# A change to a kernel

A Trainium2 kernel in Tile. Each change is traced through the code before it is run; then its result is given, and at the end why.

## The inputs

From the reference program:

~~~python
kernel_name = 'mk_conv_preact_d2_conv_nhwc128_61e03d'
~~~

The reference program's inputs, by name, type and shape:

~~~text
x: float32 [32, 56, 56, 128]
L0_conv_rpb_table: float32 [169, 4]
L0_conv_w_qkv: float32 [384, 128]
L0_conv_w_proj: float32 [128, 128]
L0_conv_b_proj: float32 [128]
L1_conv_w0: float32 [128, 128, 32]
L1_conv_w1: float32 [128, 128, 32]
L1_conv_W1: float32 [128, 512]
L1_conv_b1: float32 [512]
L1_conv_W2: float32 [512, 128]
L1_conv_b2: float32 [128]
~~~

## The kernel

This version passes the check below. Parts that the changes do not touch are left out, as marked.

~~~python
from contextlib import ExitStack
import numpy as np
import concourse.bass as bass
import concourse.tile as tile
from concourse import mybir
from concourse.masks import make_identity
from concourse._compat import with_exitstack
F32 = mybir.dt.float32
AF = mybir.ActivationFunctionType
ALU = mybir.AluOpType
AX = mybir.AxisListType
P = 128
S = 56
C = 128
WS = 7
SS = 3
SE = S + SS
NH = 4
HD = C // NH
WT = WS * WS
NWR = S // WS
RT = WS * S
NT = S * S
NM = 32
FF = 512
NF = FF // P
TC = 2 * S
NCH = NT // TC
NG = NT // (8 * S)
GT = 8 * S
NL = 4 * S
JP = 64
HB = 512
HALVES = (slice(0, P // 2), slice(P // 2, P))
SQRT_S = float(np.sqrt(float(S)))
QS = HD ** (-0.5)
FF_GROUPS = (HB, HB, HB, HB, HB, 320, 256)
FF_AT = (8, 9, 10, 12, 13, 14, 15)
KB = 32
CONV_BEGIN = NWR + 3
# ... lines 41 to 61 left out
):
    nc = tc.nc
    NB = x.shape[0]
    const = ctx.enter_context(tc.tile_pool(name="const", bufs=1))
    big = ctx.enter_context(tc.tile_pool(name="big", bufs=1))
    work = ctx.enter_context(tc.tile_pool(name="work", bufs=2))
    small = ctx.enter_context(tc.tile_pool(name="small", bufs=2))
    psum = ctx.enter_context(tc.tile_pool(name="psum", bufs=2, space=bass.MemoryType.PSUM))
    dram = ctx.enter_context(tc.tile_pool(name="dram", bufs=2, space=bass.MemoryType.DRAM))
    def bank(tag, bufs):
        return psum.tile([P, HB], F32, tag=tag, name=tag, bufs=bufs)
    def attn_bank():
        return bank("pa", 4)
    def conv_bank():
        return bank("pc", 4)
    def chunks_of(t, b, n0, n1):
        tok = t[b].rearrange("h w c -> (h w) c")
        wrap = (S - SS) // 2
        if n0 < wrap:
            e = min(n1, wrap)
            part = tok[SS * S + n0 * TC : SS * S + e * TC].rearrange("(n p) c -> p n c", p=TC)
            yield n0, e, slice(0, TC), part
        if n0 <= wrap < n1:
            yield wrap, wrap + 1, slice(0, S), t[b, S - 1].unsqueeze(1)
            yield wrap, wrap + 1, slice(S, TC), t[b, 0].unsqueeze(1)
        if n1 > wrap + 1:
            a = max(n0, wrap + 1)
            t0 = (2 * a + SS) % S * S
            part = tok[t0 : t0 + (n1 - a) * TC].rearrange("(n p) c -> p n c", p=TC)
            yield a, n1, slice(0, TC), part
    def halved(dst, lhsT, rhs, start=True, stop=True):
        for p in range(0, dst.shape[0], P // 2):
            ps = slice(p, min(p + P // 2, dst.shape[0]))
            nc.tensor.matmul(dst[ps], lhsT=lhsT[:, ps], rhs=rhs, start=start, stop=stop)
    def load_part(t, b, k):
        h = NCH // 2
        for a, e, p, src in chunks_of(x, b, k * h, (k + 1) * h):
            nc.sync.dma_start(t[p, a:e], src)
    def load_image(b, parts=2):
        t = big.tile([TC, NCH, C], F32, tag="xl", name="xl", bufs=2)
        for k in range(parts):
            load_part(t, b, k)
        return t
    xls = {0: load_image(0)}
    FIRST = ("gavg", "wqkv", "bproj")
    def const_load(shape, src, name):
        t = const.tile(shape, F32, tag=name, name=name)
        (nc.scalar if name in FIRST else nc.sync).dma_start(t, src)
        return t
    ident = const.tile([P, P], F32, tag="ident", name="ident")
    make_identity(nc, ident)
    ident_x = const.tile([TC, 2, SE], F32, tag="ident_x", name="ident_x")
    for r in range(2):
        nc.vector.tensor_copy(ident_x[:, r, :S], ident[:TC, r * S : (r + 1) * S])
        nc.vector.tensor_copy(ident_x[:, r, S:], ident[:TC, r * S : r * S + SS])
    gavg = const_load([P, P], group_avg, "gavg")
    wqkv = const_load([P, 3 * C], w_qkv_t, "wqkv")
    wproj = const_load([P, C], w_proj_t, "wproj")
    bproj = const_load([TC, C], b_proj.partition_broadcast(TC), "bproj")
    rpb = work.tile([P, 4, C], F32, tag="zT", name="rpb").rearrange("p n c -> p (n c)")
    rpb = rpb[:, : NH * WT].rearrange("p (h y x) -> p h y x", h=NH, y=WS)
    nc.vector.memset(rpb, 0.0)
    span = 2 * WS - 1
    with nc.allow_non_contiguous_dma(reason="relative position bias, once"):
        cols = work.tile([P, 4, C], F32, tag="zT", name="rpb_cols").rearrange("p n c -> p (n c)")
        cols = cols[:WS, : NH * span * WS].rearrange("p (h y x) -> p h y x", h=NH, y=span)
        for ix in range(WS):
            src = bass.AP(
                rpb_rev.tensor, rpb_rev.offset + WS - 1 - ix, [[span, NH * span], [1, WS]]
            )
            (nc.scalar if ix % 2 else nc.sync).dma_start(
# ... lines 133 to 139 left out
    mask_sb = work.tile([P, 4, C], F32, tag="res", name="mask").rearrange("p n c -> p (n c)")
# ... lines 141 to 143 left out
        rows = slice(hh * JP, hh * JP + WT)
        for k, src in enumerate((shift_mask[:, 0, 0:WT], shift_mask[:, 2, JP : JP + WT])):
            nc.sync.dma_start(mask_sb[rows, :, k], src.rearrange("r p j -> p r j"))
    NP = NWR // 2
    bm = const.tile([P, 2, 2, NP, 2, WT], F32, tag="bm", name="bm")
    nc.gpsimd.memset(bm, 0.0)
    rpb_f = rpb.rearrange("p (t u) y x -> p t u (y x)", u=2)
    def bias_and_mask(engine, r, t, half):
        rows = slice(half * JP, half * JP + WT)
        for k, p0, p1 in ((0, 0, NP - half), (1, NP - half, NP)):
            for p in range(p0, p1):
                engine.tensor_tensor(
                    bm[rows, r, t, p],
                    rpb_f[rows, t],
                    mask_sb[rows, r, k].unsqueeze(1).to_broadcast([WT, 2, WT]),
                    ALU.add,
                )
    for t in range(2):
        for half in range(2):
            bias_and_mask(nc.vector, 0, t, half)
    dct_w = const_load([TC, 2 * NM], dct, "dct_w")
    dct_h = const.tile([TC, 2 * NM], F32, tag="dct_h", name="dct_h")
# ... lines 166 to 168 left out
    idctw = const.tile([P, 2 * S], F32, tag="idctw", name="idctw")
    idcth = const.tile([P, S, 2], F32, tag="idcth", name="idcth")
    def back_weights(li):
        if li == 0:
            nc.gpsimd.memset(idctw, 0.0)
            nc.gpsimd.memset(idcth, 0.0)
        with nc.allow_non_contiguous_dma(reason="constant, once"):
            for blk in range(4 * li, 4 * li + 4):
                ls = slice(blk * NM // 2, (blk + 1) * NM // 2)
                modes = slice(blk // 2 * NM + blk % 2, (blk // 2 + 1) * NM, 2)
                nc.sync.dma_start(idctw[ls], idct_w[modes, li * 2 * S : (li + 1) * 2 * S])
                src = idct_h.rearrange("p (h r) -> p h r", r=4)[modes, :, 2 * li : 2 * li + 2]
                nc.sync.dma_start(idcth[ls, : S - SS], src[:, SS:])
                nc.sync.dma_start(idcth[ls, S - SS :], src[:, :SS])
    w1sb = const.tile([P, NM, C], F32, tag="w1sb", name="w1sb")
    w0sb = const.tile([P, NM, C], F32, tag="w0sb", name="w0sb")
    def mix_weights(k):
        dst, src = ((w1sb, w1), (w0sb, w0))[k // 4]
        m = slice(k % 4 * NM // 4, (k % 4 + 1) * NM // 4)
        nc.gpsimd.memset(dst[:, m.start, :1], 0.0)
        nc.sync.dma_start(dst[:, m], src[:, m])
    wff1 = const.tile([P, FF], F32, tag="wff1", name="wff1")
    b1sb = const.tile([P, NF], F32, tag="b1sb", name="b1sb")
    wff2 = const.tile([P, NF, C], F32, tag="wff2", name="wff2")
    b2sb = const.tile([P, C], F32, tag="b2sb", name="b2sb")
    def ff_weights():
        nc.sync.dma_start(wff1, W1)
        nc.sync.dma_start(b1sb, b1.rearrange("(f p) -> p f", p=P))
        nc.sync.dma_start(wff2, W2.rearrange("(f p) o -> p f o", p=P))
        nc.sync.dma_start(b2sb, b2.partition_broadcast(P))
    mhalf = const.tile([P, 1], F32, tag="mhalf", name="mhalf")
    nc.gpsimd.memset(mhalf, -0.5)
    gmean = const.tile([TC, P], F32, tag="gmean", name="gmean")
    nc.gpsimd.memset(gmean, 1.0 / (4 * NT))
    k_sb = big.tile([P, 2, NWR, WT], F32, tag="k", name="k")
    heads = const.tile([P, 2], F32, tag="heads", name="heads")
    nc.vector.memset(heads, 0.0)
    for h in range(NH):
        nc.vector.memset(heads[h * HD : (h + 1) * HD, h % 2 : h % 2 + 1], 1.0)
    q_sb = big.tile([P, RT + JP - WT], F32, tag="q", name="q")
    nc.gpsimd.memset(q_sb, 0.0)
    v_sb = [big.tile([P, NP, C], F32, tag=f"v{i}", name=f"v{i}") for i in range(3)]
    a_sb = [big.tile([P, NH, NP, WT], F32, tag=f"a{i}", name=f"a{i}") for i in range(2)]
    own_sb = big.tile([P, 2, NH * NP, KB], F32, tag="own_blocks", name="own_blocks")
    off_sb = big.tile([P, 2, NH * NP, KB], F32, tag="off_blocks", name="off_blocks")
    nc.gpsimd.memset(own_sb, 0.0)
    nc.gpsimd.memset(off_sb, 0.0)
    class Image:
        pass
    def image_begin(b):
        im = Image()
        im.b = b
        im.half = b not in xls
        im.x = load_image(b, 1) if im.half else xls.pop(b)
        im.xw, im.eT = {}, {}
        im.st = small.tile([P, NWR, 6], F32, tag="st0", name="st0", bufs=2)
        im.part = small.tile([TC, 2, C // 4, NWR], F32, tag="part", name="part", bufs=1)
        im.scr = dram.tile([S, S, C], F32, tag="scr", name="scr", bufs=2)
        return im
    def image_groups(im, i):
        pt = [conv_bank() if i % 4 else attn_bank() for _ in range(2)]
        pts = [
            p[:, : n * S].rearrange("p (j r s) -> p j r s", r=n, s=WS) for p, n in zip(pt, (8, 6))
        ]
        for c in range(7):
            nc.tensor.transpose(
                pts[c // 4][:, :, 2 * (c % 4) : 2 * (c % 4) + 2],
                im.x[:, WS * i // 2 + c],
                ident_x[:, :, SS:].rearrange("p r (j s) -> p j r s", s=WS),
            )
        for k in range(2):
            im.xw[i + k] = big.tile([P, RT + JP - WT], F32, tag="xw", name="xw", bufs=10)
            nc.gpsimd.memset(im.xw[i + k][:, RT:], 0.0)
            xw = im.xw[i + k][:, :RT]
            dst = xw.rearrange("p (j r s) -> p j r s", r=WS, s=WS)
            if k:
                nc.scalar.copy(dst[:, :, 0], pts[0][:, :, WS])
                nc.scalar.copy(
                    dst[:, :, 1:].rearrange("p j r s -> p j (r s)"),
                    pts[1].rearrange("p j r s -> p j (r s)"),
                )
            else:
                nc.scalar.copy(
                    dst.rearrange("p j r s -> p j (r s)"),
                    pts[0][:, :, :WS].rearrange("p j r s -> p j (r s)"),
                )
            nc.vector.bn_stats(im.st[:, i + k], xw)
        if im.b > 1:
            image_bias(im, i)
    def image_bias(im, i):
        n0, n1 = WS * i // 2, WS * (i + 2) // 2
        for a, e in ((n0, n0 + 4), (n0 + 4, n1)):
            piece = im.x[:, a:e]
            nc.gpsimd.tensor_tensor(
                piece, piece, bproj.unsqueeze(1).to_broadcast([TC, e - a, C]), ALU.add
            )
    stat = const.tile([P, C // 4], F32, tag="stat", name="stat")
    nc.vector.memset(stat, 0.0)
    def image_norm(im):
        GR = C // 16
        def average(out, src):
            sums = small.tile([P, GR], F32, tag="gsums", name="gsums", bufs=2)
            nc.vector.tensor_reduce(
                sums, src.rearrange("p (g c) -> p g c", c=4), axis=AX.X, op=ALU.add
            )
            nc.vector.tensor_scalar(
                out.rearrange("p (g c) -> p g c", c=4),
                sums.unsqueeze(2).to_broadcast([P, GR, 4]),
                0.25,
                None,
                ALU.mult,
            )
        yield
        nc.vector.bn_aggr(stat[:, 0:2], im.st)
        turned = small.tile([P, 32], F32, tag="turned", name="turned", bufs=2)
        nc.vector.transpose(turned, stat)
        mean = small.tile([P, 2, 32], F32, tag="gmeans", name="gmeans", bufs=2)
        average(mean[:, 0], turned)
        nc.vector.tensor_tensor(turned, turned, mean[:, 0], ALU.subtract)
        nc.vector.tensor_tensor(turned, turned, turned, ALU.mult)
        average(mean[:, 1], turned)
        back = small.tile([P, 2, 32], F32, tag="back", name="back", bufs=2)
        nc.vector.transpose(
            back.rearrange("p k c -> p (k c)"), mean.rearrange("p k c -> p (k c)")
        )
        gm = back[:, 0, 0:1]
        nc.vector.tensor_scalar(im.xw[0][:, RT : RT + 1], gm, -1.0, None, ALU.mult)
        ve = small.tile([P, 1], F32, tag="ve", name="ve")
        nc.vector.scalar_tensor_tensor(
            out=ve, in0=back[:, 0, 1:2], scalar=1e-5, in1=back[:, 1, 0:1], op0=ALU.add, op1=ALU.add
        )
        rstd = small.tile([P, 1], F32, tag="rstd0", name="rstd0")
        nc.gpsimd.tensor_tensor(rstd, ve, mhalf, ALU.pow)
        im.w = work.tile([P, 3 * C], F32, tag="wn", name="wn")
        im.bias = small.tile([P, 5], F32, tag="bqkv", name="bqkv")
        yield
        nb = small.tile([P, 1], F32, tag="nb0", name="nb0")
        nc.vector.scalar_tensor_tensor(
            out=nb, in0=gm, scalar=-1.0, in1=rstd, op0=ALU.mult, op1=ALU.mult
        )
        nc.scalar.mul(im.w, wqkv, rstd)
        yield
        pb = attn_bank()
        halved(pb[:, 0:1], wqkv[:, 2 * C :], nb)
        nc.vector.tensor_copy(im.bias[:, 2:3], pb[:, 0:1])
        yield
    def attn_qk(im, i, first):
        n = RT if i else RT + 1
        q, src = q_sb, im.xw[i][:, :n]
        pq = attn_bank()
        halved(pq[:, :n], im.w[:, 0:C], src)
        if i == 0:
            nc.scalar.mul(im.bias[:, 0:1], pq[:, RT:n], QS)
        nc.scalar.activation(
            q[:, :RT], pq[:, :RT], AF.Identity, bias=im.bias[:, 0:1], scale=QS
        )
        pk = attn_bank()
        halved(pk[:, :n], im.w[:, C : 2 * C], src)
        if i == 0:
            for u in range(2):
                nc.scalar.mul(im.bias[:, 3 + u : 4 + u], pk[:, RT:n], heads[:, u : u + 1])
        pk3 = pk[:, :RT].rearrange("p (w j) -> p w j", j=WT)
        nc.scalar.activation(
            k_sb[:, 0], pk3, AF.Identity, bias=im.bias[:, 3:4], scale=heads[:, 0:1]
        )
        if first:
            nc.scalar.activation(
                k_sb[:, 1], pk3, AF.Identity, bias=im.bias[:, 4:5], scale=heads[:, 1:2]
            )
        else:
            nc.vector.tensor_scalar(
                k_sb[:, 1], pk3, heads[:, 1:2], im.bias[:, 4:5], ALU.mult, ALU.add
            )
    def attn_v(im, i, r):
        pv = attn_bank()
        for w in range(NWR):
            hs = HALVES[w % 2]
            j = w // 2
            nc.tensor.matmul(
                pv[hs, j * C : (j + 1) * C],
                lhsT=im.xw[i][:, w * WT : w * WT + JP],
                rhs=im.w[:, 2 * C : 3 * C],
                start=True,
                stop=True,
            )
        nc.scalar.copy(v_sb[r % 3].rearrange("j p c -> j (p c)"), pv)
    def attn_scores(im, i, r):
        q, a = q_sb, a_sb[r % 2]
        ps = [attn_bank(), attn_bank()]
        for pr in range(NP):
            for hp in range(2):
                cs = HALVES[hp]
                for e in range(2):
                    w = 2 * pr + e
                    nc.tensor.matmul(
                        ps[hp][HALVES[e], pr * 2 * WT : (pr + 1) * 2 * WT],
                        lhsT=q[cs, w * WT : w * WT + JP],
# ... lines 366 to 376 left out
    def attn_max(r):
        a3 = a_sb[r % 2].rearrange("p t w j -> p (t w) j")
        mx = small.tile([P, 2 * NWR], F32, tag="mx", name="mx")
        nc.vector.tensor_reduce(mx, a3, axis=AX.X, op=ALU.max)
        nc.gpsimd.tensor_tensor(
            a3, a3, mx.unsqueeze(2).to_broadcast([P, 2 * NWR, WT]), ALU.subtract
        )
    def attn_exp(r):
        a2 = a_sb[r % 2].rearrange("p t w j -> p (t w j)")
        nc.scalar.activation(a2, a2, AF.Exp)
    def attn_divide(r, turn):
        a3 = a_sb[r % 2].rearrange("p t w j -> p (t w) j")
        sm = small.tile([P, 2 * NWR], F32, tag="sm", name="sm")
        nc.vector.tensor_reduce(sm, a3, axis=AX.X, op=ALU.add)
        rs = small.tile([P, 2 * NWR], F32, tag="rs", name="rs")
        nc.vector.reciprocal(rs, sm)
        turn()
        for dst in (off_sb, own_sb):
            for k, (j0, n) in enumerate(((0, KB), (KB, WT - KB))):
                nc.gpsimd.tensor_tensor(
                    dst[:, k, :, :n],
                    a3[:, :, j0 : j0 + n],
                    rs.unsqueeze(2).to_broadcast([P, 2 * NWR, n]),
                    ALU.mult,
                )
        for p in range(0, P, JP):
            lo, hi = slice(p, p + KB), slice(p + KB, p + JP)
            nc.sync.dma_start(own_sb[lo, 1], off_sb[hi, 0])
            nc.sync.dma_start(own_sb[hi, 0], off_sb[lo, 1])
    def attn_transpose(im, i):
        eT = work.tile([P, NH * NP, JP], F32, tag="eT", name="eT")
        nc.vector.transpose(eT.rearrange("p t (k j) -> p k t j", k=2), own_sb)
        im.eT[i] = eT
    def attn_values(im, i, r):
        v = v_sb[r % 3]
        po = [attn_bank(), attn_bank()]
        HALF = RT // 2
        po4 = [p[:, :HALF].rearrange("p (r n s) -> p n r s", r=WS, s=WS) for p in po]
        eT = im.eT.pop(i)
        for pr in range(NP):
            for h in range(NH):
                for u in range(2):
                    ks = slice(u * JP, u * JP + WT)
                    nc.tensor.matmul(
                        po4[u][h * HD : (h + 1) * HD, pr],
                        lhsT=v[ks, pr, h * HD : (h + 1) * HD],
                        rhs=eT[ks, h * NP + pr, :WT],
                        start=True,
                        stop=True,
                    )
        if i % 2 == 0:
            im.oT = work.tile([P, 2 * RT], F32, tag="oT", name="oT")
        oT = im.oT
        oTr = oT[:, i % 2 * RT : (i % 2 + 1) * RT].rearrange("p (r x) -> p r x", x=S)
        for u in range(2):
            src = po[u][:, :HALF].rearrange("p (r f x) -> p r f x", r=WS, f=NP)
            n = NP - u
            dst = bass.AP(
                oTr.tensor,
                oTr[:, :, SS + u * WS :].offset,
                [oTr.ap[0], [S, WS], [2 * WS, n], [1, WS]],
            )
            parts = [(dst, src[:, :, :n])]
            if u:
                parts += [
                    (oTr[:, :, S - WS + SS :], src[:, :, n, : WS - SS]),
                    (oTr[:, :, 0:SS], src[:, :, n, WS - SS :]),
                ]
            for d, f in parts:
                if u:
                    nc.vector.tensor_scalar(d, f, im.bias[:, 2:3], None, ALU.add)
                else:
                    nc.scalar.activation(d, f, AF.Identity, bias=im.bias[:, 2:3])
    def attn_project(im, i):
        oT = im.oT
        n0, n1 = WS * i // 2, WS * (i + 1) // 2
        base = i // 2 * WS
        pp = attn_bank()
        for n in range(n0, n1):
            halved(
                pp[:TC, (n - n0) * C : (n - n0 + 1) * C],
                oT[:, (n - base) * TC : (n - base + 1) * TC],
                wproj,
            )
        piece = im.x[:, n0:n1]
        nc.vector.tensor_tensor(
            piece,
            pp[:TC, : (n1 - n0) * C].rearrange("p (n c) -> p n c", c=C),
            piece,
            ALU.add,
        )
        nc.sync.dma_start(
            im.scr[2 * n0 : 2 * n1].rearrange("(n r) w c -> (r w) n c", r=2), piece
        )
    def attn_sums(im, i):
        n0, n1 = WS * i // 2, WS * (i + 1) // 2
        piece = im.x[:, n0:n1]
        nc.vector.tensor_reduce(
            im.part[:, 0, :, i],
            piece.rearrange("p n (g c) -> p g n c", c=4),
            axis=AX.XY,
            op=ALU.add,
        )
        yield
        sq = work.tile([P, 4, C], F32, tag="z", name="sq", bufs=3)[:TC, : n1 - n0]
        nc.scalar.activation(sq, piece, AF.Square)
        nc.vector.tensor_reduce(
            im.part[:, 1, :, i],
            sq.rearrange("p n (g c) -> p g n c", c=4),
            axis=AX.XY,
            op=ALU.add,
        )
        yield
    def fourier_stats(im):
        tot = small.tile([TC, 2, C // 4], F32, tag="tot", name="tot")
        nc.vector.tensor_reduce(
            tot.rearrange("p k g -> p (k g)"),
            im.part.rearrange("p k g i -> p (k g) i")[:, :, : NWR - 1],
            axis=AX.X,
            op=ALU.add,
        )
        yield
        pg = attn_bank()
        rows = (tot, im.part[:, :, :, NWR - 1])
        for k, t in enumerate(rows):
            t = t.rearrange("p k g -> p (k g)")
            halved(pg[:, : C // 2], gmean, t, start=(k == 0), stop=(k == 1))
        own = small.tile([P, 2, C // 4], F32, tag="own", name="own", bufs=1)
        nc.vector.scalar_tensor_tensor(
            out=own,
            in0=pg[:, : C // 2].rearrange("p (k g) -> p k g", k=2),
            scalar=4.0,
            in1=gavg.rearrange("p (g c) -> p g c", c=4)[:, :, 0]
            .unsqueeze(1)
            .to_broadcast([P, 2, C // 4]),
            op0=ALU.mult,
            op1=ALU.mult,
        )
        ms = small.tile([P, 2], F32, tag="ms", name="ms")
        nc.vector.tensor_reduce(ms, own, axis=AX.X, op=ALU.add)
        nm2 = small.tile([P, 1], F32, tag="nm2", name="nm2")
        nc.vector.scalar_tensor_tensor(
            out=nm2, in0=ms[:, 0:1], scalar=-1.0, in1=ms[:, 0:1], op0=ALU.mult, op1=ALU.mult
        )
        ve = small.tile([P, 1], F32, tag="ve1", name="ve1")
        nc.vector.scalar_tensor_tensor(
            out=ve, in0=nm2, scalar=1e-5, in1=ms[:, 1:2], op0=ALU.add, op1=ALU.add
        )
        rstd = small.tile([P, 1], F32, tag="rstd1", name="rstd1")
        nc.gpsimd.tensor_tensor(rstd, ve, mhalf, ALU.pow)
        shift = small.tile([P, 1], F32, tag="shift", name="shift")
        nc.vector.scalar_tensor_tensor(
            out=shift, in0=ms[:, 0:1], scalar=-SQRT_S, in1=rstd, op0=ALU.mult, op1=ALU.mult
        )
        im.rstd, im.shift = rstd, shift
        im.zT, im.zscr = {}, {}
        yield
    CH = 7
    def transform(im, width, g):
        if g == 0:
            y = big.tile([P, NM * S + JP - S], F32, tag="y", name="y", bufs=2)
            nc.gpsimd.memset(y[:, NM * S :], 0.0)
            if width:
                im.yw = y
            else:
                im.yh = y
        y = im.yw if width else im.yh
        if width:
            tok = im.x[:, CH * g : CH * (g + 1)]
        else:
            tok = im.cols.pop(g)
        dct_sb = dct_w if width else dct_h
        py = conv_bank()
        for c in range(CH):
            for hs in HALVES:
                nc.tensor.matmul(
                    py[hs, c * 2 * NM : (c + 1) * 2 * NM],
                    lhsT=tok[:, c, hs],
                    rhs=dct_sb,
                    start=True,
                    stop=True,
                )
        y = y[:, : NM * S].rearrange("p (k s) -> p k s", s=S)
        nc.scalar.mul(
            y[:, :, 2 * CH * g : 2 * CH * (g + 1)].rearrange("p k (n r) -> p k n r", r=2),
            py[:, : 2 * CH * NM].rearrange("p (n k r) -> p k n r", k=NM, r=2),
            im.rstd,
        )
        if g == NCH // CH - 1:
            nc.scalar.activation(y[:, 0], y[:, 0], AF.Identity, bias=im.shift)
    def load_columns(im, g):
        t = work.tile([TC, CH, C], F32, tag="htok", name="htok", bufs=2)
        src = im.scr.rearrange("h (n r) c -> r h n c", r=2)
        for r in range(2):
            nc.sync.dma_start(t[r * S : (r + 1) * S], src[r, :, CH * g : CH * (g + 1)])
        im.cols[g] = t
    def mix(im, width, g):
        y, wmix = (im.yw, w0sb) if width else (im.yh, w1sb)
        if g == 0:
            im.zscr[width] = dram.tile([S, 2, NM // 2, C], F32, tag="zscr", name="zscr", bufs=3)
# ... lines 577 to 587 left out
        z = work.tile([P, 4, C], F32, tag="z", name="z", bufs=3)
# ... lines 589 to 593 left out
    LINES = [(l, min(16, S - l)) for l in range(0, S, 16)]
    def load_modes(im, width, g):
        l0, n = LINES[g]
        zT = work.tile([P, 4, C], F32, tag="zT", name="zT", bufs=2)
        nc.sync.dma_start(
            zT[:, : n // 4],
            im.zscr[width][l0 : l0 + n].rearrange("(m r) u k c -> (r u k) m c", r=4),
        )
        im.zT[width, g] = zT
    def modes_back(im, width, g):
        if not width and g == 0:
            im.xf = big.tile([P, S, S], F32, tag="xf", name="xf", bufs=2)
# ... lines 606 to 630 left out
    def ff_in(im, g):
        t0, n = sum(FF_GROUPS[:g]), FF_GROUPS[g]
        k, last = n // P, n % P
        xff = im.xf.rearrange("p r w -> p (r w)")
        scr_tok = im.scr.rearrange("h w c -> (h w) c")
        res = work.tile([P, 4, C], F32, tag="res", name="res")
        nc.sync.dma_start(
            res[:, :k], scr_tok[t0 : t0 + k * P].rearrange("(n p) c -> p n c", p=P)
        )
        if last:
            nc.sync.dma_start(res[:last, k], scr_tok[t0 + k * P : t0 + n])
        for c0, c1, m in ((0, k, P), (k, k + 1, last)):
            if m:
                nc.gpsimd.tensor_tensor(
                    res[:m, c0:c1],
                    res[:m, c0:c1],
                    b2sb[:m].unsqueeze(1).to_broadcast([m, c1 - c0, C]),
                    ALU.add,
                )
        im.res = res
        im.hid = []
        for f in range(NF):
            ph = conv_bank()
            halved(ph[:, :n], wff1[:, f * P : (f + 1) * P], xff[:, t0 : t0 + n])
            hf = work.tile([P, HB], F32, tag="hid", name="hid", bufs=NF)
            nc.scalar.activation(hf[:, :n], ph[:, :n], AF.Relu, bias=b1sb[:, f : f + 1])
            im.hid.append(hf)
    def ff_out(im, g):
        t0, n = sum(FF_GROUPS[:g]), FF_GROUPS[g]
        k, last = n // P, n % P
# ... lines 661 to 673 left out
        parts = [(0, k, P), (k, k + 1, last)]
# ... lines 675 to 701 left out
    images = {}
    def row(r):
        return (images[r // NWR], r % NWR) if 0 <= r < NB * NWR else (None, 0)
    def fourier(cycle):
        b, c = divmod(cycle - CONV_BEGIN, NWR)
        return [(images[b - k], c + k * NWR) for k in (1, 0) if 0 <= b - k < NB]
    def back_groups(c):
        if c in (5, 6, 7, 8):
            return [(c >= 7, (c + 1) % 2 * 2 + j) for j in range(2)]
        return []
    def load_back(cycle):
        for im, c in fourier(cycle):
            for width, g in back_groups(c):
                load_modes(im, width, g)
    def nothing():
        while True:
            yield
    def start_stats(im):
        im.stats = fourier_stats(im)
        im.cols = {}
        next(im.stats)
    def load_first(cycle):
        for im, c in fourier(cycle):
            if c == 0:
                load_columns(im, 0)
                load_columns(im, 1)
    def divide_and_turn(cycle):
        def turn():
            im, i = row(cycle - 2)
            if im:
                attn_transpose(im, i)
        if row(cycle - 1)[0]:
            attn_divide(cycle - 1, turn)
        else:
            turn()
    def halves_first(cycle, norm):
        begins = [im for im, c in fourier(cycle) if c == 0]
        for im in begins:
            if cycle > CONV_BEGIN:
                start_stats(im)
        last, j = row(cycle - 4)
        sums = attn_sums(last, j) if last and cycle > CONV_BEGIN else nothing()
        if not begins:
            divide_and_turn(cycle)
        next(sums)
        im, i = row(cycle)
        if begins:
            next(sums)
            divide_and_turn(cycle)
        if im:
            attn_qk(im, i, False)
        if has_ff(cycle):
            next(norm, None)
        if not begins:
            next(sums)
        for im, c in fourier(cycle):
            if c in FF_AT:
                ff_in(im, FF_AT.index(c))
    def has_ff(cycle):
        return any(c in FF_AT for _, c in fourier(cycle))
    def half_columns(cycle, rest=False):
        for im, c in fourier(cycle):
            if rest and c != 3:
                continue
            if c == 0:
                next(im.stats)
                for g in range(4):
                    transform(im, True, g)
            elif c in (1, 2):
                for g in (2 * c - 2, 2 * c - 1):
                    transform(im, False, g)
                    if c == 1:
                        load_columns(im, g + 2)
            elif c == 3:
                for g in range(2):
                    mix(im, False, g + 2 * rest)
            elif c in (4, 5):
                for g in (2 * c - 8, 2 * c - 7):
                    mix(im, True, g)
    def quarters(cycle):
        def back():
            for im, c in fourier(cycle):
                for width, g in back_groups(c):
                    modes_back(im, width, g)
        if not has_ff(cycle):
            back()
        im, i = row(cycle)
        if im:
            attn_scores(im, i, cycle)
        if has_ff(cycle):
            back()
    def eighths(cycle):
        im, i = row(cycle - 3)
        if im:
            attn_values(im, i, cycle - 3)
    def next_groups(cycle):
        b, i = divmod(cycle, NWR)
        if b + 1 < NB:
            for j in ({4: (0, 2), 5: (4, 6)} if b == 0 else {6: (0, 2, 4, 6)}).get(i, ()):
                image_groups(images[b + 1], j)
    def last_out(cycle):
        for im, c in fourier(cycle):
            if c in FF_AT:
                ff_out(im, FF_AT.index(c))
    def halves_last(cycle, norm):
        im, i = row(cycle)
        if im:
            attn_v(im, i, cycle)
        if has_ff(cycle):
            half_columns(cycle)
        half_columns(cycle, True)
        load_back(cycle + 1)
        next_begin(cycle)
        load_first(cycle)
        next(norm, None)
        if row(cycle)[0]:
            attn_exp(cycle)
        im, j = row(cycle - 3)
        if im:
            last_out(cycle)
            attn_project(im, j)
    def next_begin(cycle):
        b, i = divmod(cycle, NWR)
        if b + 1 < NB and i == 3:
            images[b + 1] = image_begin(b + 1)
        if b + 1 < NB and i == 4 and images[b + 1].half:
            load_part(images[b + 1].x, b + 1, 1)
    def first_rows(cycle, norm):
        im, i = row(cycle)
        if im:
            attn_qk(im, i, True)
        if cycle:
            attn_exp(cycle - 1)
        im3, i3 = row(cycle - 3)
        if im3:
            attn_values(im3, i3, cycle - 3)
        divide_and_turn(cycle)
        if im:
            attn_scores(im, i, cycle)
            attn_max(cycle)
        if im3:
            attn_project(im3, i3)
        next(norm, None)
        last, j = row(cycle - 4)
        if last:
            for _ in attn_sums(last, j):
                pass
        if im:
            attn_v(im, i, cycle)
        if cycle < NWR // 2:
            image_bias(im, 2 * cycle)
        elif cycle >= NWR - 2 and cycle < NWR + 2:
            image_bias(images[1], 2 * (cycle - NWR + 2))
        if cycle in (4, 5):
            for half in range(2):
                bias_and_mask(nc.gpsimd, 1, cycle - 4, half)
        next_begin(cycle)
        next_groups(cycle)
        if cycle == 0 and NB > 1:
            xls[1] = load_image(1)
        if 1 < cycle < 10:
            mix_weights(cycle - 2)
        if cycle in (6, 7):
            back_weights(cycle - 6)
        if cycle == 8:
            ff_weights()
        if cycle == CONV_BEGIN - 1:
            start_stats(im3)
            for _ in attn_sums(im3, i3):
                pass
            attn_exp(cycle)
    ET = mybir.EngineType
    with tc.manual_schedule(engines={ET.PE, ET.Activation, ET.DVE, ET.Pool}):
        images[0] = image_begin(0)
        for i in range(0, NWR, 2):
            image_groups(images[0], i)
        norm = image_norm(images[0])
        for _ in range(3):
            next(norm)
        for cycle in range(NB * NWR + CONV_BEGIN + FF_AT[-1] - NWR + 1):
            if cycle < CONV_BEGIN:
                first_rows(cycle, norm)
            else:
                halves_first(cycle, norm)
                if not row(cycle - 3)[0]:
                    half_columns(cycle)
                    half_columns(cycle, True)
                    load_first(cycle)
                    last_out(cycle)
                    quarters(cycle)
                    load_back(cycle + 1)
                    continue
                if not has_ff(cycle):
                    half_columns(cycle)
                eighths(cycle)
                quarters(cycle)
                if not has_ff(cycle):
                    next(norm, None)
                if row(cycle)[0]:
                    attn_max(cycle)
                next_groups(cycle)
                halves_last(cycle, norm)
            b, i = divmod(cycle, NWR)
            if i == (NWR - 2 if b else NWR - 3) and b + 1 < NB:
                norm = image_norm(images[b + 1])
                next(norm, None)
def _constants():
    inner, edge = np.zeros(WS, np.int64), (np.arange(WS) >= WS - SS).astype(np.int64)
    mask = np.zeros((2, 3, P, WT), np.float32)
    for r, rows in enumerate((inner, edge)):
        for s in range(3):
            for half in range(2):
                cols = edge if (s == 2 and half == 1) else inner
                region = (2 * rows[:, None] + cols[None, :]).reshape(-1)
                m = np.where(region[:, None] != region[None, :], -100.0, 0.0)
                mask[r, s, half * JP : half * JP + WT] = m
    gavg = np.kron(np.eye(C // 4), np.full((4, 4), 0.25)).astype(np.float32)
    n = np.arange(S)
    d = np.cos(np.pi * (n[None, :] + 0.5) * np.arange(NM)[:, None] / S) * np.sqrt(2.0 / S)
    d[0] = np.sqrt(1.0 / S)
    two, four = np.eye(2), np.eye(4)
    dct = np.einsum("rq,kw->rwkq", two, d).reshape(TC, 2 * NM)
    idct_w = np.einsum("rq,kw->rkqw", four, d).reshape(4 * NM, NL)
    idct_h = np.einsum("rq,kh->rkhq", four, d).reshape(4 * NM, NL)
    out = {"shift_mask": mask, "group_avg": gavg, "dct": dct}
    out |= {"idct_w": idct_w, "idct_h": idct_h}
    return {k: np.ascontiguousarray(v, dtype=np.float32) for k, v in out.items()}
def kernel(**inputs):
# ... lines 930 to 948 left out
    for name, a in given.items():
        a = np.ascontiguousarray(a)
        arrays[f"in_{name}_dram"] = a
        args.append(
            nc.dram_tensor(
# ... lines 954 to 956 left out
    args.append(nc.dram_tensor("out_0_dram", x.shape, F32, kind="ExternalOutput").ap())
# ... lines 958 to 962 left out
~~~

## The check

Each version is built for the chip and then run in the instruction-level simulator with its race detector on. The run must end, and the outputs must be finite and agree with the reference within bounds. A version can fail by a data race, a semaphore race, a deadlock, NaN or inf, wrong values, a read of memory that it has not written, or a refusal by the build. The simulator fills memory that was never written with NaN and refuses most reads of bytes that still belong to an earlier tile. Tile gives a tile its slot at its first write; tiles of one tag take their slots in the order in which the code first writes them, while other ready work may be reordered; a deadlock over slots is found when the kernel is built. The race detector takes semaphore waits and drains, with what follows from them, as order. Queue order serves between TensorE's matmuls and transposes, except in the row-tile case below; on another engine it does not order a compute instruction's write after an earlier compute instruction's read, whatever the distance. It also counts as data races, when nothing orders them, two engines on one PSUM bank and 32-partition quadrant, reads included; two matmuls from different row tiles of one tiling mode into one bank and quadrant; and two Pool instructions in which different Q7 cores both read or both write the same 16 partitions, the cores being counted from each operand's start partition. A wait on an engine's compute instruction covers its earlier compute instructions. Most reads of SBUF or PSUM bytes last written under another tensor's name are refused, padding included.

## Change 1, to the kernel above

~~~diff
--- before.py
+++ after.py
@@ -3,7 +3,6 @@
 import concourse.bass as bass
 import concourse.tile as tile
 from concourse import mybir
-from concourse.masks import make_identity
 from concourse._compat import with_exitstack
 F32 = mybir.dt.float32
 AF = mybir.ActivationFunctionType
@@ -14,7 +13,6 @@
 C = 128
 WS = 7
 SS = 3
-SE = S + SS
 NH = 4
 HD = C // NH
 WT = WS * WS
@@ -93,27 +91,41 @@
         for p in range(0, dst.shape[0], P // 2):
             ps = slice(p, min(p + P // 2, dst.shape[0]))
             nc.tensor.matmul(dst[ps], lhsT=lhsT[:, ps], rhs=rhs, start=start, stop=stop)
-    def load_part(t, b, k):
-        h = NCH // 2
-        for a, e, p, src in chunks_of(x, b, k * h, (k + 1) * h):
-            nc.sync.dma_start(t[p, a:e], src)
-    def load_image(b, parts=2):
-        t = big.tile([TC, NCH, C], F32, tag="xl", name="xl", bufs=2)
-        for k in range(parts):
-            load_part(t, b, k)
+    def load_tokens(im, i):
+        n0, n1 = WS * i // 2, WS * (i + 1) // 2
+        t = work.tile([TC, 4, C], F32, tag="xr", name="xr", bufs=2)
+        for a, e, p, src in chunks_of(x, im.b, n0, n1):
+            nc.sync.dma_start(t[p, a - n0 : e - n0], src)
+        im.xr[i] = t
+    def add_bias(im, i):
+        n = WS * (i + 1) // 2 - WS * i // 2
+        piece = im.xr[i][:, :n]
+        nc.gpsimd.tensor_tensor(
+            piece, piece, bproj.unsqueeze(1).to_broadcast([TC, n, C]), ALU.add
+        )
+    HW = S // 2
+    def load_columns_of(dst, b, k, w0, w1, both=False):
+        rows = slice(k * (S - KB), k * (S - KB) + KB)
+        for cb in range(C // KB):
+            cs = slice(cb * KB, (cb + 1) * KB)
+            (nc.scalar if both and cb % 2 else nc.sync).dma_start(dst[cs], x[b, rows, w0:w1, cs])
+    def load_quarter(b, k, u):
+        t = work.tile([P, HW, KB], F32, tag="xin", name="xin", bufs=1)
+        load_columns_of(t, b, k, u * HW, (u + 1) * HW)
         return t
-    xls = {0: load_image(0)}
+    xins = {}
+    for k in range(2):
+        first = big.tile([P, NM * S + JP - S], F32, tag="y", name="xin_first", bufs=2)
+        first = first[:, : S * KB].rearrange("p (w c) -> p w c", w=S)
+        load_columns_of(first, 0, k, 0, S, True)
+        for u in range(2):
+            xins[0, k, u] = first[:, u * HW : (u + 1) * HW]
+    x1 = big.tile([TC, NCH, C], F32, tag="x1", name="x1")
     FIRST = ("gavg", "wqkv", "bproj")
     def const_load(shape, src, name):
         t = const.tile(shape, F32, tag=name, name=name)
         (nc.scalar if name in FIRST else nc.sync).dma_start(t, src)
         return t
-    ident = const.tile([P, P], F32, tag="ident", name="ident")
-    make_identity(nc, ident)
-    ident_x = const.tile([TC, 2, SE], F32, tag="ident_x", name="ident_x")
-    for r in range(2):
-        nc.vector.tensor_copy(ident_x[:, r, :S], ident[:TC, r * S : (r + 1) * S])
-        nc.vector.tensor_copy(ident_x[:, r, S:], ident[:TC, r * S : r * S + SS])
     gavg = const_load([P, P], group_avg, "gavg")
     wqkv = const_load([P, 3 * C], w_qkv_t, "wqkv")
     wproj = const_load([P, C], w_proj_t, "wproj")
@@ -218,50 +230,42 @@
     def image_begin(b):
         im = Image()
         im.b = b
-        im.half = b not in xls
-        im.x = load_image(b, 1) if im.half else xls.pop(b)
-        im.xw, im.eT = {}, {}
+        im.half, im.xw, im.xr, im.eT = {}, {}, {}, {}
         im.st = small.tile([P, NWR, 6], F32, tag="st0", name="st0", bufs=2)
         im.part = small.tile([TC, 2, C // 4, NWR], F32, tag="part", name="part", bufs=1)
         im.scr = dram.tile([S, S, C], F32, tag="scr", name="scr", bufs=2)
         return im
-    def image_groups(im, i):
-        pt = [conv_bank() if i % 4 else attn_bank() for _ in range(2)]
-        pts = [
-            p[:, : n * S].rearrange("p (j r s) -> p j r s", r=n, s=WS) for p, n in zip(pt, (8, 6))
-        ]
-        for c in range(7):
-            nc.tensor.transpose(
-                pts[c // 4][:, :, 2 * (c % 4) : 2 * (c % 4) + 2],
-                im.x[:, WS * i // 2 + c],
-                ident_x[:, :, SS:].rearrange("p r (j s) -> p j r s", s=WS),
-            )
-        for k in range(2):
-            im.xw[i + k] = big.tile([P, RT + JP - WT], F32, tag="xw", name="xw", bufs=10)
-            nc.gpsimd.memset(im.xw[i + k][:, RT:], 0.0)
-            xw = im.xw[i + k][:, :RT]
-            dst = xw.rearrange("p (j r s) -> p j r s", r=WS, s=WS)
+    ROWS = (KB, KB + SS)
+    def turn_quarter(im, k, u):
+        slot = WS * ROWS[k]
+        if u == 0:
+            im.half[k] = big.tile(
+                [P, NWR * WS * ROWS[1] + JP - WT], F32, tag="xw", name="xw", bufs=3
+            )
+            nc.gpsimd.memset(im.half[k][:, NWR * slot : NWR * slot + JP - WT], 0.0)
+        slots = im.half[k][:, : NWR * slot].rearrange("p (j h s) -> p s j h", j=NWR, s=WS)
+        slots = slots[:, :, :, :KB]
+        xin = xins.pop((im.b, k, u)).rearrange("p (m s) c -> p s m c", s=WS)
+        m0, m1 = u * NP, (u + 1) * NP
+        nc.vector.transpose(slots[:, : WS - SS, m0:m1], xin[:, SS:])
+        if u == 0:
+            nc.vector.transpose(slots[:, WS - SS :, NWR - 1], xin[:, :SS, 0])
+            nc.vector.transpose(slots[:, WS - SS :, : NP - 1], xin[:, :SS, 1:])
+        else:
+            nc.vector.transpose(slots[:, WS - SS :, m0 - 1 : m1 - 1], xin[:, :SS])
             if k:
-                nc.scalar.copy(dst[:, :, 0], pts[0][:, :, WS])
-                nc.scalar.copy(
-                    dst[:, :, 1:].rearrange("p j r s -> p j (r s)"),
-                    pts[1].rearrange("p j r s -> p j (r s)"),
+                a, b = (
+                    t[:, : NWR * WS * n].rearrange("p (j h s) -> p j h s", j=NWR, s=WS)
+                    for t, n in zip((im.half[0], im.half[1]), ROWS)
                 )
-            else:
-                nc.scalar.copy(
-                    dst.rearrange("p j r s -> p j (r s)"),
-                    pts[0][:, :, :WS].rearrange("p j r s -> p j (r s)"),
-                )
-            nc.vector.bn_stats(im.st[:, i + k], xw)
-        if im.b > 1:
-            image_bias(im, i)
-    def image_bias(im, i):
-        n0, n1 = WS * i // 2, WS * (i + 2) // 2
-        for a, e in ((n0, n0 + 4), (n0 + 4, n1)):
-            piece = im.x[:, a:e]
-            nc.gpsimd.tensor_tensor(
-                piece, piece, bproj.unsqueeze(1).to_broadcast([TC, e - a, C]), ALU.add
-            )
+                nc.gpsimd.tensor_copy(b[:, :, KB:], a[:, :, :SS])
+        im.first = (SS * WS, WS * WS)
+        windows = im.half[k][:, : NWR * slot].rearrange("p (j t) -> p j t", j=NWR)
+        for i in range(NP):
+            t0 = im.first[k] + i * WT
+            im.xw[NP * k + i] = windows[:, :, t0 : t0 + WT]
+    def row_stats(im, i):
+        nc.vector.bn_stats(im.st[:, i], im.xw[i])
     stat = const.tile([P, C // 4], F32, tag="stat", name="stat")
     nc.vector.memset(stat, 0.0)
     def image_norm(im):
@@ -292,7 +296,8 @@
             back.rearrange("p k c -> p (k c)"), mean.rearrange("p k c -> p (k c)")
         )
         gm = back[:, 0, 0:1]
-        nc.vector.tensor_scalar(im.xw[0][:, RT : RT + 1], gm, -1.0, None, ALU.mult)
+        im.mean = small.tile([P, 1], F32, tag="mean0", name="mean0")
+        nc.vector.tensor_scalar(im.mean, gm, -1.0, None, ALU.mult)
         ve = small.tile([P, 1], F32, tag="ve", name="ve")
         nc.vector.scalar_tensor_tensor(
             out=ve, in0=back[:, 0, 1:2], scalar=1e-5, in1=back[:, 1, 0:1], op0=ALU.add, op1=ALU.add
@@ -312,41 +317,41 @@
         halved(pb[:, 0:1], wqkv[:, 2 * C :], nb)
         nc.vector.tensor_copy(im.bias[:, 2:3], pb[:, 0:1])
         yield
-    def attn_qk(im, i, first):
-        n = RT if i else RT + 1
-        q, src = q_sb, im.xw[i][:, :n]
-        pq = attn_bank()
-        halved(pq[:, :n], im.w[:, 0:C], src)
+    def attn_qk(im, i):
+        def product(part):
+            p = attn_bank()
+            w = im.w[:, part * C : (part + 1) * C]
+            halved(p[:, :RT].rearrange("p (j t) -> p j t", t=WT), w, im.xw[i])
+            if i == 0:
+                halved(p[:, RT : RT + 1], w, im.mean)
+            return p
+        pq = product(0)
         if i == 0:
-            nc.scalar.mul(im.bias[:, 0:1], pq[:, RT:n], QS)
+            nc.scalar.mul(im.bias[:, 0:1], pq[:, RT : RT + 1], QS)
         nc.scalar.activation(
-            q[:, :RT], pq[:, :RT], AF.Identity, bias=im.bias[:, 0:1], scale=QS
-        )
-        pk = attn_bank()
-        halved(pk[:, :n], im.w[:, C : 2 * C], src)
+            q_sb[:, :RT], pq[:, :RT], AF.Identity, bias=im.bias[:, 0:1], scale=QS
+        )
+        pk = product(1)
         if i == 0:
             for u in range(2):
-                nc.scalar.mul(im.bias[:, 3 + u : 4 + u], pk[:, RT:n], heads[:, u : u + 1])
-        pk3 = pk[:, :RT].rearrange("p (w j) -> p w j", j=WT)
-        nc.scalar.activation(
-            k_sb[:, 0], pk3, AF.Identity, bias=im.bias[:, 3:4], scale=heads[:, 0:1]
-        )
-        if first:
+                nc.scalar.mul(
+                    im.bias[:, 3 + u : 4 + u], pk[:, RT : RT + 1], heads[:, u : u + 1]
+                )
+        for u in range(2):
             nc.scalar.activation(
-                k_sb[:, 1], pk3, AF.Identity, bias=im.bias[:, 4:5], scale=heads[:, 1:2]
-            )
-        else:
-            nc.vector.tensor_scalar(
-                k_sb[:, 1], pk3, heads[:, 1:2], im.bias[:, 4:5], ALU.mult, ALU.add
+                k_sb[:, u],
+                pk[:, :RT].rearrange("p (w j) -> p w j", j=WT),
+                AF.Identity,
+                bias=im.bias[:, 3 + u : 4 + u],
+                scale=heads[:, u : u + 1],
             )
     def attn_v(im, i, r):
         pv = attn_bank()
         for w in range(NWR):
-            hs = HALVES[w % 2]
-            j = w // 2
+            t0 = w * WS * ROWS[i // NP] + im.first[i // NP] + i % NP * WT
             nc.tensor.matmul(
-                pv[hs, j * C : (j + 1) * C],
-                lhsT=im.xw[i][:, w * WT : w * WT + JP],
+                pv[HALVES[w % 2], w // 2 * C : (w // 2 + 1) * C],
+                lhsT=im.half[i // NP][:, t0 : t0 + JP],
                 rhs=im.w[:, 2 * C : 3 * C],
                 start=True,
                 stop=True,
@@ -458,11 +463,11 @@
                 oT[:, (n - base) * TC : (n - base + 1) * TC],
                 wproj,
             )
-        piece = im.x[:, n0:n1]
+        piece = x1[:, n0:n1]
         nc.vector.tensor_tensor(
             piece,
             pp[:TC, : (n1 - n0) * C].rearrange("p (n c) -> p n c", c=C),
-            piece,
+            im.xr.pop(i)[:, : n1 - n0],
             ALU.add,
         )
         nc.sync.dma_start(
@@ -470,14 +475,13 @@
         )
     def attn_sums(im, i):
         n0, n1 = WS * i // 2, WS * (i + 1) // 2
-        piece = im.x[:, n0:n1]
+        piece = x1[:, n0:n1]
         nc.vector.tensor_reduce(
             im.part[:, 0, :, i],
             piece.rearrange("p n (g c) -> p g n c", c=4),
             axis=AX.XY,
             op=ALU.add,
         )
-        yield
         sq = work.tile([P, 4, C], F32, tag="z", name="sq", bufs=3)[:TC, : n1 - n0]
         nc.scalar.activation(sq, piece, AF.Square)
         nc.vector.tensor_reduce(
@@ -486,7 +490,6 @@
             axis=AX.XY,
             op=ALU.add,
         )
-        yield
     def fourier_stats(im):
         tot = small.tile([TC, 2, C // 4], F32, tag="tot", name="tot")
         nc.vector.tensor_reduce(
@@ -542,7 +545,7 @@
                 im.yh = y
         y = im.yw if width else im.yh
         if width:
-            tok = im.x[:, CH * g : CH * (g + 1)]
+            tok = x1[:, CH * g : CH * (g + 1)]
         else:
             tok = im.cols.pop(g)
         dct_sb = dct_w if width else dct_h
@@ -713,9 +716,6 @@
         for im, c in fourier(cycle):
             for width, g in back_groups(c):
                 load_modes(im, width, g)
-    def nothing():
-        while True:
-            yield
     def start_stats(im):
         im.stats = fourier_stats(im)
         im.cols = {}
@@ -734,29 +734,30 @@
             attn_divide(cycle - 1, turn)
         else:
             turn()
+    def tokens(cycle):
+        im, i = row(cycle - 2)
+        if im:
+            load_tokens(im, i)
+            add_bias(im, i)
     def halves_first(cycle, norm):
         begins = [im for im, c in fourier(cycle) if c == 0]
         for im in begins:
             if cycle > CONV_BEGIN:
                 start_stats(im)
         last, j = row(cycle - 4)
-        sums = attn_sums(last, j) if last and cycle > CONV_BEGIN else nothing()
-        if not begins:
-            divide_and_turn(cycle)
-        next(sums)
+        if last and cycle > CONV_BEGIN:
+            attn_sums(last, j)
+        divide_and_turn(cycle)
         im, i = row(cycle)
-        if begins:
-            next(sums)
-            divide_and_turn(cycle)
         if im:
-            attn_qk(im, i, False)
+            attn_qk(im, i)
         if has_ff(cycle):
             next(norm, None)
-        if not begins:
-            next(sums)
         for im, c in fourier(cycle):
             if c in FF_AT:
                 ff_in(im, FF_AT.index(c))
+        for im in begins:
+            next(im.stats)
     def has_ff(cycle):
         return any(c in FF_AT for _, c in fourier(cycle))
     def half_columns(cycle, rest=False):
@@ -764,7 +765,6 @@
             if rest and c != 3:
                 continue
             if c == 0:
-                next(im.stats)
                 for g in range(4):
                     transform(im, True, g)
             elif c in (1, 2):
@@ -796,9 +796,11 @@
             attn_values(im, i, cycle - 3)
     def next_groups(cycle):
         b, i = divmod(cycle, NWR)
-        if b + 1 < NB:
-            for j in ({4: (0, 2), 5: (4, 6)} if b == 0 else {6: (0, 2, 4, 6)}).get(i, ()):
-                image_groups(images[b + 1], j)
+        if b + 1 < NB and NP - 1 <= i < 2 * NP - 1:
+            im, k = images[b + 1], i - NP + 1
+            turn_quarter(im, k // 2, k % 2)
+            for j in ((), (0, 1), (2, 3), (4, 5, 6, 7))[k]:
+                row_stats(im, j)
     def last_out(cycle):
         for im, c in fourier(cycle):
             if c in FF_AT:
@@ -822,14 +824,15 @@
             attn_project(im, j)
     def next_begin(cycle):
         b, i = divmod(cycle, NWR)
-        if b + 1 < NB and i == 3:
-            images[b + 1] = image_begin(b + 1)
-        if b + 1 < NB and i == 4 and images[b + 1].half:
-            load_part(images[b + 1].x, b + 1, 1)
+        if b + 1 < NB and NP - 2 <= i < 2 * NP - 2:
+            k = i - NP + 2
+            if k == 0:
+                images[b + 1] = image_begin(b + 1)
+            xins[b + 1, k // 2, k % 2] = load_quarter(b + 1, k // 2, k % 2)
     def first_rows(cycle, norm):
         im, i = row(cycle)
         if im:
-            attn_qk(im, i, True)
+            attn_qk(im, i)
         if cycle:
             attn_exp(cycle - 1)
         im3, i3 = row(cycle - 3)
@@ -844,21 +847,15 @@
         next(norm, None)
         last, j = row(cycle - 4)
         if last:
-            for _ in attn_sums(last, j):
-                pass
+            attn_sums(last, j)
         if im:
             attn_v(im, i, cycle)
-        if cycle < NWR // 2:
-            image_bias(im, 2 * cycle)
-        elif cycle >= NWR - 2 and cycle < NWR + 2:
-            image_bias(images[1], 2 * (cycle - NWR + 2))
+        tokens(cycle)
         if cycle in (4, 5):
             for half in range(2):
                 bias_and_mask(nc.gpsimd, 1, cycle - 4, half)
         next_begin(cycle)
         next_groups(cycle)
-        if cycle == 0 and NB > 1:
-            xls[1] = load_image(1)
         if 1 < cycle < 10:
             mix_weights(cycle - 2)
         if cycle in (6, 7):
@@ -867,14 +864,16 @@
             ff_weights()
         if cycle == CONV_BEGIN - 1:
             start_stats(im3)
-            for _ in attn_sums(im3, i3):
-                pass
+            attn_sums(im3, i3)
             attn_exp(cycle)
     ET = mybir.EngineType
     with tc.manual_schedule(engines={ET.PE, ET.Activation, ET.DVE, ET.Pool}):
         images[0] = image_begin(0)
-        for i in range(0, NWR, 2):
-            image_groups(images[0], i)
+        for k in range(2):
+            for u in range(2):
+                turn_quarter(images[0], k, u)
+            for i in range(NP * k, NP * k + NP):
+                row_stats(images[0], i)
         norm = image_norm(images[0])
         for _ in range(3):
             next(norm)
@@ -899,12 +898,14 @@
                     next(norm, None)
                 if row(cycle)[0]:
                     attn_max(cycle)
+                tokens(cycle)
                 next_groups(cycle)
                 halves_last(cycle, norm)
             b, i = divmod(cycle, NWR)
-            if i == (NWR - 2 if b else NWR - 3) and b + 1 < NB:
+            if i == NWR - 2 and b + 1 < NB:
                 norm = image_norm(images[b + 1])
-                next(norm, None)
+                for _ in range(1 if b else 2):
+                    next(norm)
 def _constants():
     inner, edge = np.zeros(WS, np.int64), (np.arange(WS) >= WS - SS).astype(np.int64)
     mask = np.zeros((2, 3, P, WT), np.float32)
~~~

### Trace

1. The diff, hunk by hunk.
   - `make_identity`, `SE`, `ident`, `ident_x` and the `xl` images go.
   - New tiles are `xr` (work, 2), `xin` (work, 1), `xin_first` in tag `y` (big, 2), and one shared `x1`.
   - `turn_quarter` fills `im.half[k]` (tag `xw`, now 3 large slots) by VectorE transposes and one Pool copy. `row_stats` gives `bn_stats` a [P,8,49] view.
   - The mean moves to its own `mean0` tile. `attn_qk` writes each product by two `halved` calls, and `attn_v` reads `im.half`.
   - `attn_project` and `attn_sums` use `x1`. The sums are no longer a generator, and the second `next(im.stats)` moves to the end of `halves_first`.
   - `tokens`, `next_begin`, `next_groups` and the norm start are rescheduled.

2. Space. Removed: `xl` 2·14336 = 28672 B, `xw` 10·407·4 = 16280 B, identities 512 + 472 B, 45936 B in all. Added: `x1` 14336, `xw` 3·1975·4 = 23700, `xin` 3584, `xr` 4096, 45716 B, with `mean0` a few tens of bytes. `xin_first` has the shape of `y`, 1800 floats, and uses 56·32 = 1792. There is no growth worth a refusal.

3. Does the load match the transpose? `dst[cs]` puts 32 image rows on partitions 32cb..32cb+31, with 32 channels innermost. A 32×32 block transpose leaves channel 32cb+c on its partition with 32 rows along the free axis, which is what `slots` names by `h`. Each transpose reads and writes SBUF; its three free dims (4,4,32) equal the output's. The VectorE page gives blocks of 32×32, and these never cross a block. It fits.

4. Columns. Shifted column 7j+s is image column 7j+s+3. For residue 3..6, s = residue−3 and j = m: `slots[:, :4, m0:m1]` from `xin[:, SS:]`. For residue 0..2, s = 4+residue and j = m−1: u=0 sends m=0 to window 7 and m=1..3 to 0..2; u=1 sends m=4..7 to 3..6. All eight windows get seven columns.

5. Rows. Half 0 holds rows 0..31; rows 3..30 serve i=0..3. `first[0]` is 21; i=3 reads 168..216 of a 224 slot. Half 1 holds rows 24..55 and then 0..2; i=4 starts at row 31, index 7, offset 49; i=7 reads 196..244 of 245. Rows 32..34 come from `nc.gpsimd.tensor_copy(b[:, :, KB:], a[:, :, :SS])`, both [P,8,3,7] in SBUF, after half 0 is complete. Its readers, `row_stats(7)` and the attention of row 7, come later in the code.

6. Is the padding read by `attn_v` written? Half 0, w=7, i=3: 1568+168+64 = 1800, with the memset covering 1792..1806. Half 1, w=7, i=7: 1715+49+147+64 = 1975, the exact end of the memset. For smaller w the 15 extra tokens fall in the next slot, written and finite; `attn_values` reads only 49 rows per half of `v`. No unwritten byte.

7. `halved` on the 3-D output: 8·49 = 392 fp32 columns, then column 392, inside a 512-column bank. The second matmul starts its own group and clears the bits of its quadrants. The Trainium skill's PSUM page says that this clears bits and not data, and the first group has no further matmul to accumulate. Both halves stay separate column tiles with K=128, so there are no row tiles.

8. `xin` has one slot, and `first_rows` calls `next_begin` before `next_groups`. Does cycle 3 lock up? The DMAs of quarter 1 wait for quarter 0's release. That needs the VectorE transposes traced just afterwards, which need only quarter 0 (loaded in cycle 2) and a free `xw` slot. Nothing on VectorE before them needs quarter 1. The SP queue is outside `manual_schedule`, so other ready DMAs can pass. Cycles 4 and 5 repeat this. In the main loop `next_groups` comes first. No cycle.

9. `xw` slots. Image 0 takes two and image 1 half 0 takes the third in cycle 3. Image 1 half 1 comes in cycle 5, after `attn_v` of row 3 in cycle 3 was the last use of image 0 half 0. Image 2 half 0 comes in cycle 11, after row 7; its half 1 in cycle 13, after row 11. Pool's memset never waits on later work.

10. `xr` has two slots. In cycle 3 of `first_rows`, project of row 0 precedes loading row 1. In cycle 12 of the main loop, row 10 is loaded while row 9 lives and row 8 was popped in cycle 11. For i=7, chunks 24..25, the split 26 and 27 write every column of n=4; for i=0, n=3 and `add_bias` touches just three. Written before read.

11. One `x1` for all images: can image 1 overwrite what image 0's transform needs? Cycle 11 has no ff, so `half_columns` runs its four transforms before `halves_last` projects row 8 into `x1[:, 0:3]`. In cycle 19 ff exists, but `half_columns(cycle)` in `halves_last` still precedes `attn_project`. The sums of row 15 are in `halves_first`. Program order is right, and Tile tracks the write-after-read through the tile's accesses.

12. Statistics. In cycle 10 `start_stats` precedes row 7's sums, and `tot` needs only rows 0..6, the last being summed earlier in that cycle. Column 7 is read by the second `next` in cycle 11. In cycle 19 the order is start, sums, then `next`. `part` has one slot, and its next first write is in cycle 12, after that read. `pg` takes a `pa` bank after both q/k banks have their readers in order.

13. Norm. Quarter 3 is turned in cycle 6 and rows 4..7 counted; two `next` calls then reach the mean. Cycle 7 writes `im.w`, and cycle 8 reads it and `im.mean`. Later images start in cycle 14, and two steps run in cycle 15 before the attention of cycle 16. This holds.

14. `bn_stats` now takes [P,8,49] with a strided outer dim and a [P,6] output. Does it yield one set over 392 elements? Nothing printed shows a split per outer index, and the count of elements is unchanged; the Trainium skill does not say how the builder treats it. The strided `h` output of the transpose is likewise an access pattern, not a layout change. Both remain small build risks. Omitted lines could still name `ident` or `SE`; that cannot be judged.

15. Weighing: no fault follows from the printed lines. The riskiest accesses are the single `xin` slot, closed by the order in step 8, and the shared `x1`, closed by `half_columns` standing before `attn_project`. The expectation is a pass, with the 3-D `bn_stats` operand as the main residue.

Verdict before the run: it passes the check (chance of passing: 77 in 100).

### Result

The version passed the check. It also gave the right result on a Trainium2 chip.

## Why change 1 passed

A near version read memory that it had not written, or went out of bounds:

~~~text
RuntimeError: Attempt to read data for sbuf tensor wn_1040 (id: 110) accessed memory that's uninitialized
~~~

From that version to this one:

~~~diff
--- before.py
+++ after.py
@@ -905,5 +905,6 @@
             if i == NWR - 2 and b + 1 < NB:
                 norm = image_norm(images[b + 1])
-                next(norm, None)
+                for _ in range(1 if b else 2):
+                    next(norm)
 def _constants():
     inner, edge = np.zeros(WS, np.int64), (np.arange(WS) >= WS - SS).astype(np.int64)
~~~

Likely the easiest place to break is the start of the next image's norm. `image_norm` is a generator: its first `next` does nothing, the second computes the statistics and creates `im.w`, and only the third runs `nc.scalar.mul(im.w, wqkv, rstd)`.

For image 1 the start comes at the end of cycle 6 (`i == NWR - 2`), just after `next_groups` has turned the last quarter and run `row_stats` for rows 4 to 7. `first_rows` gives one `next(norm, None)` per cycle, placed after `attn_qk`. With `range(1 if b else 2)`, cycle 6 takes steps one and two, cycle 7 takes step three, and `attn_qk` of cycle 8 finds the weights written.

The near version had one `next` in cycle 6. Step two then fell in cycle 7, and step three fell in cycle 8 behind `attn_qk`, whose `w = im.w[...]` feeds matmuls from a tile that nothing had written. The message names `wn`, the tag of `im.w`.

One step is enough for `b` of 1 or more: the cycle that follows the start calls `next(norm, None)` twice before the new image's first `attn_qk`.

The deciding rule, from the check and the message, is that a matmul's read of unwritten bytes is refused. The order comes from the code.

The trace in hindsight. Step 13 decided it: it counts two calls in cycle 6, the write of `im.w` in cycle 7 and the read in cycle 8. The last step ranks `xin`, `x1` and `bn_stats` as the risks and leaves this one out.

Step 1 is false in "writes each product by two `halved` calls": the second call, for the mean column, stands under `if i == 0`, so the other rows make one call per product.

Step 3 is false in "its three free dims (4,4,32)": only the `xin[:, SS:]` transposes have that shape; the others are (3,32), (3,3,32) and (3,4,32).

Step 6 is false in "the 15 extra tokens fall in the next slot": all 15 do so only for i=7. For i=3 the read ends at 232 of a 224 slot, so 8 do, and for i=4 it ends at 113 of 245, so none do. All are written.

The pass settles the `bn_stats` view, the strided transposes and the omitted-name doubt of step 14.

To carry over. When a change moves the start of a generator that is advanced once per cycle, count its steps up to the yield that follows the first write of each tile, and compare with the first reader's place inside its cycle, for the first image and for later ones separately.
